# A change to a kernel

A Trainium2 kernel in Tile. Each change is traced through the code before it is run; then its result is given, and at the end why.

## The inputs

From the reference program:

~~~python
kernel_name = 'mk_adaln_d2_jaxref_r8_508d01'
~~~

The reference program's inputs, by name, type and shape:

~~~text
L0_attn_x: float32 [32, 256, 128]
L0_attn_Wq: float32 [128, 128]
L0_attn_bq: float32 [128]
L0_attn_Wk: float32 [128, 128]
L0_attn_bk: float32 [128]
L0_attn_Wv: float32 [128, 128]
L0_attn_bv: float32 [128]
L0_attn_Wo: float32 [128, 128]
L0_attn_bo: float32 [128]
L0_attn_slopes: float32 [16]
L0_ffn_router_weight: float32 [128, 16]
L0_ffn_gate_up_proj: float32 [16, 128, 128]
L0_ffn_gate_up_proj_bias: float32 [16, 128]
L0_ffn_down_proj: float32 [16, 64, 128]
L0_ffn_down_proj_bias: float32 [16, 128]
L0_c: float32 [32, 128]
L0_wmod: float32 [128, 768]
L1_attn_W_query: float32 [16, 128, 8]
L1_attn_W_key: float32 [16, 128, 8]
L1_attn_W_val: float32 [16, 128, 8]
L1_attn_W_out: float32 [16, 8, 128]
L1_ffn_router_w: float32 [16, 128]
L1_ffn_Wg: float32 [16, 128, 64]
L1_ffn_Wu: float32 [16, 128, 64]
L1_ffn_Wd: float32 [16, 64, 128]
L1_ffn_Sg: float32 [128, 256]
L1_ffn_Su: float32 [128, 256]
L1_ffn_Sd: float32 [256, 128]
L1_ffn_shared_gate_w: float32 [128, 1]
L1_c: float32 [32, 128]
L1_wmod: float32 [128, 768]
~~~

## The kernel

This version passes the check below.

~~~python
import math
from contextlib import ExitStack
import concourse.bass as bass
import concourse.tile as tile
from concourse import mybir
from concourse.masks import make_identity
from concourse._compat import with_exitstack
F32 = mybir.dt.float32
U32 = mybir.dt.uint32
AF = mybir.ActivationFunctionType
ALU = mybir.AluOpType
AX = mybir.AxisListType
PSUM = bass.MemoryType.PSUM
B, S, D = 32, 256, 128
H, HD = 16, 8
E, FI, FS = 16, 64, 256
EPS = 1e-5
P = 128
CB = 2
CT = CB * S
NT = CT // P
NCHUNK = B // CB
NQ = S // P
G, J, R = 2, 8, 16
ST, A, W = 4, 2, 32
R_ROW, R_COL = HD, HD + 1
NPAIR = E // 2
ALPHA, LIMIT = 1.702, 7.0
V_BQ, V_BK, V_SQ, V_SK, V_KONE, V_QONE, V_BO, V_BG, V_BU, V_SG = 0, 2, 4, 6, 8, 9, 10, 11, 19, 27
NVEC = 28
@with_exitstack
def two_layers(
    ctx: ExitStack,
    tc: tile.TileContext,
    x: bass.AP,
    cT0: bass.AP,
    cT1: bass.AP,
    wmod0: bass.AP,
    wmod1: bass.AP,
    vecs: bass.AP,
    bv: bass.AP,
    sel: bass.AP,
    wq0: bass.AP,
    wk0: bass.AP,
    wv0: bass.AP,
    wo0: bass.AP,
    wr0: bass.AP,
    wg0: bass.AP,
    wu0: bass.AP,
    wd0: bass.AP,
    bd0: bass.AP,
    wq1: bass.AP,
    wk1: bass.AP,
    wv1: bass.AP,
    wo1: bass.AP,
    wr1: bass.AP,
    wg1: bass.AP,
    wu1: bass.AP,
    wd1: bass.AP,
    sg1: bass.AP,
    su1: bass.AP,
    sd1: bass.AP,
    out: bass.AP,
):
    nc = tc.nc
    scale = 1.0 / math.sqrt(HD)
    const = ctx.enter_context(tc.tile_pool(name="const", bufs=1))
    def loaded(name, src, shape, eng=None):
        t = const.tile(shape, F32, tag=name, name=name)
        (eng or nc.sync).dma_start(t, src)
        return t
    xs = []
    def load_x(c):
        t = const.tile([P, NT, D], F32, tag=f"x{c}", name=f"x{c}")
        nc.sync.dma_start(t, x[c * CB : (c + 1) * CB].rearrange("b (t p) f -> p (b t) f", p=P))
        xs.append(t)
    load_x(0)
    vec = loaded("vec", vecs, [P, NVEC], nc.scalar)
    wq = [loaded("wq0", wq0, [P, G * P])]
    wk = [loaded("wk0", wk0, [P, G * P])]
    wv = [loaded("wv0", wv0, [P, D])]
    bvc = loaded("bvc", bv.rearrange("(p n) -> p n", n=1), [P, 1], nc.scalar)
    wo = [loaded("wo0", wo0, [P, D])]
    wr = [loaded("wr0", wr0, [P, E])]
    for c in range(1, NCHUNK):
        load_x(c)
    sel_sb = loaded("sel", sel, [E, NPAIR * P])
    wg = [loaded("wg0", wg0, [P, E * FI])]
    wu = [loaded("wu0", wu0, [P, E * FI])]
    wd = [loaded("wd0", wd0, [P, NPAIR * D])]
    bd = loaded("bd0", bd0, [E, D])
    wq.append(loaded("wq1", wq1, [P, G * P]))
    wk.append(loaded("wk1", wk1, [P, G * P]))
    wv.append(loaded("wv1", wv1, [P, D]))
    wo.append(loaded("wo1", wo1, [P, D]))
    wr.append(loaded("wr1", wr1, [P, E]))
    wg.append(loaded("wg1", wg1, [P, E * FI]))
    wu.append(loaded("wu1", wu1, [P, E * FI]))
    wd.append(loaded("wd1", wd1, [P, NPAIR * D]))
    sg = loaded("sg1", sg1, [P, FS])
    su = loaded("su1", su1, [P, FS])
    sd = loaded("sd1", sd1, [P, 2, D])
    ident = const.tile([P, P], F32, tag="ident", name="ident")
    make_identity(nc, ident)
    mhalf = const.tile([P, NT], F32, tag="mhalf", name="mhalf")
    nc.gpsimd.memset(mhalf, -0.5)
    pos = const.tile([P, S], F32, tag="pos", name="pos")
    nc.gpsimd.iota(pos, [[1, S]], base=0, channel_multiplier=0, allow_small_or_imprecise_dtypes=True)
    iota_e = const.tile([P, NT, E], F32, tag="iota_e", name="iota_e")
    nc.gpsimd.iota(iota_e, [[0, NT], [1, E]], base=0, channel_multiplier=0, allow_small_or_imprecise_dtypes=True)
    vaug = []
    for i in range(2):
        t = const.tile([P, NT, G * ST, A, W], F32, tag=f"vaug{i}", name=f"vaug{i}")
        nc.gpsimd.memset(t, 0.0)
        for a in range(A):
            nc.gpsimd.memset(t[:, :, :, a, a * R + HD : a * R + HD + 1], 1.0)
        vaug.append(t)
    mpad = []
    for i in range(2):
        t = const.tile([P, G, NQ, J, R], F32, tag=f"mpad{i}", name=f"mpad{i}")
        nc.gpsimd.memset(t, 0.0)
        mpad.append(t)
    bqs = const.tile([P, G], F32, tag="bqs", name="bqs")
    nc.vector.tensor_scalar(
        bqs, vec[:, V_BQ : V_BQ + G], scale, vec[:, V_QONE : V_QONE + 1], ALU.mult, ALU.add
    )
    masks = const.tile([P, A], F32, tag="masks", name="masks")
    nc.vector.tensor_reduce(
        masks, ident.rearrange("p (j a r) -> p a j r", a=A, r=R), AX.XY, ALU.add
    )
    kadd = const.tile([P, G, S], F32, tag="kadd", name="kadd")
    for g in range(G):
        nc.vector.tensor_scalar(
            kadd[:, g, :], pos, vec[:, V_SK + g : V_SK + g + 1], vec[:, V_BK + g : V_BK + g + 1], ALU.mult, ALU.add
        )
    sgw = const.tile([P, P], F32, tag="sgw", name="sgw")
    nc.vector.tensor_copy(sgw, vec[:, V_SG : V_SG + 1].to_broadcast([P, P]))
    mods = []
    with tc.tile_pool(name="mod", bufs=2) as mp, tc.tile_pool(name="modp", bufs=2, space=PSUM) as mpp:
        for l in range(2):
            ct = mp.tile([P, B], F32, tag="ct", name=f"ct{l}")
            nc.scalar.dma_start(ct, (cT0, cT1)[l])
            wm = mp.tile([P, 6 * D], F32, tag="wm", name=f"wm{l}")
            nc.scalar.dma_start(wm, (wmod0, wmod1)[l])
            sig = mp.tile([P, B], F32, tag="sig", name=f"sig{l}")
            nc.scalar.activation(sig, ct, AF.Sigmoid)
            act = mp.tile([P, B], F32, tag="silu", name=f"silu{l}")
            nc.vector.tensor_tensor(act, ct, sig, ALU.mult)
            ps = mpp.tile([P, 6, B], F32, tag="ps", name=f"modps{l}")
            for k in range(6):
                nc.tensor.matmul(
                    ps[:, k, :], wm[:, k * D : (k + 1) * D], act, start=True, stop=True
                )
            m = const.tile([P, 6, B], F32, tag=f"mod{l}", name=f"mod{l}")
            nc.vector.tensor_copy(m, ps)
            for k in (1, 4):
                nc.vector.tensor_scalar(m[:, k, :], m[:, k, :], 1.0, None, ALU.add)
            for k in (2, 5):
                sgn = mp.tile([P, B], F32, tag="sgn", name=f"sgn{l}_{k}")
                nc.vector.tensor_scalar(sgn, m[:, k, :], 0.0, 2.0, ALU.is_ge, ALU.mult)
                neg = mp.tile([P, B], F32, tag="neg", name=f"neg{l}_{k}")
                nc.vector.tensor_scalar(neg, m[:, k, :], -1.0, 0.25, ALU.mult, ALU.max)
                mag = mp.tile([P, B], F32, tag="mag", name=f"mag{l}_{k}")
                nc.vector.tensor_tensor(mag, m[:, k, :], neg, ALU.max)
                nc.vector.scalar_tensor_tensor(m[:, k, :], sgn, -1.0, mag, ALU.add, ALU.mult)
            mods.append(m)
        bop = mpp.tile([P, 1], F32, tag="ps", name="bop")
        nc.tensor.matmul(bop, wo[0], bvc, start=True, stop=True)
        bo = const.tile([P, 1], F32, tag="bo", name="bo")
        nc.vector.tensor_tensor(bo, bop, vec[:, V_BO : V_BO + 1], ALU.add)
    gabo = const.tile([P, B], F32, tag="gabo", name="gabo")
    nc.vector.tensor_scalar(gabo, mods[0][:, 2, :], bo, None, ALU.mult)
    h2s = [const.tile([P, CT], F32, tag=f"h2_{c}", name=f"h2_{c}") for c in range(NCHUNK)]
    scs = [const.tile([P, NT, E], F32, tag=f"sc_{c}", name=f"sc_{c}") for c in range(NCHUNK)]
    def per_seq(t, i):
        return t[:, i * S : (i + 1) * S]
    def normed(c, pools, u):
        work, small, _ = pools
        st = small.tile([P, NT, 6], F32, tag="st", name=f"st{u}")
        mv = small.tile([P, NT, 2], F32, tag="mv", name=f"mv{u}")
        for t in range(NT):
            nc.vector.bn_stats(st[:, t, :], xs[c][:, t, :])
            nc.vector.bn_aggr(mv[:, t, :], st[:, t, :])
        ve = small.tile([P, NT], F32, tag="ve", name=f"ve{u}")
        nc.vector.tensor_scalar(ve, mv[:, :, 1], EPS, None, ALU.add)
        rstd = small.tile([P, NT], F32, tag="rstd", name=f"rstd{u}")
        nc.gpsimd.tensor_tensor(rstd, ve, mhalf, ALU.pow)
        xn = work.tile([P, NT, D], F32, tag="xn", name=f"xn{u}")
        for t in range(NT):
            nc.gpsimd.tensor_scalar(
                xn[:, t, :], xs[c][:, t, :], mv[:, t, 0:1], rstd[:, t : t + 1], ALU.subtract, ALU.mult
            )
        return xn
    def turned(xn, mm, u):
        ps = mm.tile([P, CT], F32, tag="mm", name=f"xnT{u}")
        for t in range(NT):
            nc.tensor.transpose(ps[:, t * P : (t + 1) * P], xn[:, t, :], ident)
        return ps
    def modulated(ps, c, l, k, hT):
        for i in range(CB):
            b = c * CB + i
            nc.scalar.activation(
                per_seq(hT, i),
                per_seq(ps, i),
                AF.Identity,
                bias=mods[l][:, k, b : b + 1],
                scale=mods[l][:, k + 1, b : b + 1],
            )
    def scaled(yT, c, l, k, bias, work, u):
        y2 = work.tile([P, CT], F32, tag="y2", name=f"y2{u}")
        for i in range(CB):
            b = c * CB + i
            nc.scalar.activation(
                per_seq(y2, i),
                per_seq(yT, i),
                AF.Identity,
                bias=0.0 if bias is None else bias[:, b : b + 1],
                scale=mods[l][:, k, b : b + 1],
            )
        return y2
    def returned(y2, mm, u):
        back = mm.tile([P, NT, P], F32, tag="mm", name=f"back{u}")
        for t in range(NT):
            nc.tensor.transpose(back[:, t, :], y2[:, t * P : (t + 1) * P], ident)
        return back
    def added(back, c):
        nc.vector.tensor_tensor(xs[c], back, xs[c], ALU.add)
    def router(lp, c, l, small, u):
        val = small.tile([P, NT, E], F32, tag="val", name=f"val{u}")
        m8 = small.tile([P, NT, 8], F32, tag="m8", name=f"m8{u}")
        i8 = small.tile([P, NT, 8], U32, tag="i8", name=f"i8{u}")
        ix = small.tile([P, NT, 2], F32, tag="ix", name=f"ix{u}")
        def two():
            for t in range(NT):
                nc.vector.max(m8[:, t, :], val[:, t, :])
                nc.vector.max_index(i8[:, t, :], m8[:, t, :], val[:, t, :])
            nc.vector.tensor_copy(ix, i8[:, :, 0:2])
        if l == 0:
            nc.vector.tensor_copy(val, lp)
            two()
            d = small.tile([P, NT, 2], F32, tag="d", name=f"d{u}")
            nc.vector.tensor_tensor(
                d, m8[:, :, 0:2], m8[:, :, 0:1].to_broadcast([P, NT, 2]), ALU.subtract
            )
            top = small.tile([P, NT, 2], F32, tag="top", name=f"top{u}")
            nc.scalar.activation(top, d, AF.Exp)
            yield
        else:
            lg = small.tile([P, NT, E], F32, tag="lg", name=f"lg{u}")
            nc.vector.tensor_copy(lg, lp)
            mx = small.tile([P, NT, 1], F32, tag="mx", name=f"mx{u}")
            nc.vector.tensor_reduce(mx[:, :, 0], lg, AX.X, ALU.max)
            nc.vector.tensor_tensor(lg, lg, mx.to_broadcast([P, NT, E]), ALU.subtract)
            ex = small.tile([P, NT, E], F32, tag="ex", name=f"ex{u}")
            nc.scalar.activation(ex, lg, AF.Exp)
            yield
            sm = small.tile([P, NT, 1], F32, tag="sm", name=f"sm{u}")
            nc.vector.tensor_reduce(sm[:, :, 0], ex, AX.X, ALU.add)
            nc.vector.reciprocal(sm, sm)
            nc.vector.tensor_tensor(val, ex, sm.to_broadcast([P, NT, E]), ALU.mult)
            two()
            top = m8
        yield
        w = small.tile([P, NT, 2], F32, tag="w", name=f"w{u}")
        rs = small.tile([P, NT, 1], F32, tag="rs", name=f"rs{u}")
        nc.vector.tensor_tensor(rs, top[:, :, 0:1], top[:, :, 1:2], ALU.add)
        nc.vector.reciprocal(rs, rs)
        nc.vector.tensor_tensor(w, top[:, :, 0:2], rs.to_broadcast([P, NT, 2]), ALU.mult)
        oh = [small.tile([P, NT, E], F32, tag=f"oh{n}", name=f"oh{n}{u}") for n in range(2)]
        for n in range(2):
            nc.vector.tensor_tensor(
                oh[n], iota_e, ix[:, :, n : n + 1].to_broadcast([P, NT, E]), ALU.is_equal
            )
            nc.gpsimd.tensor_tensor(
                oh[n], oh[n], w[:, :, n : n + 1].to_broadcast([P, NT, E]), ALU.mult
            )
        nc.gpsimd.tensor_tensor(scs[c], oh[0], oh[1], ALU.add)
        yield
    def attention_phase(l):
        et = mybir.EngineType
        with (
            tc.tile_pool(name=f"aw{l}", bufs=2) as work,
            tc.tile_pool(name=f"a1{l}", bufs=1) as once,
            tc.tile_pool(name=f"as{l}", bufs=2) as small,
            tc.tile_pool(name=f"ae{l}", bufs=5) as expp,
            tc.tile_pool(name=f"psc{l}", bufs=3, space=PSUM) as psc,
            tc.tile_pool(name=f"ppv{l}", bufs=1, space=PSUM) as ppv,
            tc.tile_pool(name=f"pmm{l}", bufs=1, space=PSUM) as mm,
            tc.manual_schedule(engines={et.PE, et.Activation, et.DVE, et.Pool}),
        ):
            qas, kas, krs, q2s, exs, pvs, cus, ctxs = {}, {}, {}, {}, {}, {}, {}, {}
            xns, hTs, cxs, y2s, ps, routes = {}, {}, {}, {}, {}, {}
            def unit(t):
                b, w = divmod(t, 4)
                c, w2 = divmod(b, CB * G)
                return c, w2 // G, w2 % G, w // 2, w % 2
            NU = NCHUNK * CB * G * 4
            def single(name):
                return mm.tile([P, CT], F32, tag="mm", name=name)
            def norm_a(c):
                xns[c, 0] = normed(c, (work, small, mm), f"_a{l}_{c}")
            def norm_b(c):
                xns[c, 1] = normed(c, (work, small, mm), f"_b{l}_{c}")
            def turn_a(c):
                ps["ta", c] = turned(xns[c, 0], mm, f"_a{l}_{c}")
            def mod_a(c):
                hTs[c] = once.tile([P, CT], F32, tag="hT", name=f"hT_a{l}_{c}")
                modulated(ps["ta", c], c, l, 0, hTs[c])
            def turn_b(c):
                ps["tb", c] = turned(xns[c, 1], mm, f"_b{l}_{c}")
            def mod_b(c):
                modulated(ps["tb", c], c, l, 3, h2s[c])
            def proj_q(c, g):
                ps["q", c, g] = single(f"qp_{l}_{c}_{g}")
                nc.tensor.matmul(
                    ps["q", c, g], wq[l][:, g * P : (g + 1) * P], hTs[c], start=True, stop=True
                )
            def keep_q(c, g):
                if g == 0:
                    qas[c] = work.tile([P, G, CT], F32, tag="qa", name=f"qa_{l}_{c}")
                to, of = qas[c][:, g, :], ps["q", c, g]
                if l == 0:
                    nc.scalar.activation(to, of, AF.Identity, bias=bqs[:, g : g + 1], scale=scale)
                else:
                    nc.scalar.mul(to, of, scale)
            def proj_k(c, g):
                ps["k", c, g] = single(f"kp_{l}_{c}_{g}")
                nc.tensor.matmul(
                    ps["k", c, g], wk[l][:, g * P : (g + 1) * P], hTs[c], start=True, stop=True
                )
            def keep_k(c, g):
                if g == 0:
                    krs[c] = once.tile([P, G, CT], F32, tag="kr", name=f"kr_{l}_{c}")
                to, of = krs[c][:, g, :], ps["k", c, g]
                if l == 0:
                    nc.vector.tensor_tensor(
                        to.rearrange("p (i s) -> p i s", i=CB),
                        of.rearrange("p (i s) -> p i s", i=CB),
                        kadd[:, g : g + 1, :].to_broadcast([P, CB, S]),
                        ALU.add,
                    )
                else:
                    nc.scalar.copy(to, of)
            def mask_k(c):
                kas[c] = work.tile([P, A, G, CT], F32, tag="ka", name=f"ka_{l}_{c}")
                for a in range(A):
                    nc.gpsimd.tensor_scalar(
                        kas[c][:, a],
                        krs[c],
                        vec[:, V_KONE : V_KONE + 1],
                        masks[:, a : a + 1],
                        ALU.add,
                        ALU.mult,
                    )
            def proj_v(c):
                vp = mm.tile([P, NT, D], F32, tag="mm", name=f"vp_{l}_{c}")
                for t in range(NT):
                    nc.tensor.matmul(
                        vp[:, t, :], hTs[c][:, t * P : (t + 1) * P], wv[l], start=True, stop=True
                    )
                ps["v", c] = vp
            def keep_v(c):
                for a in range(A):
                    nc.vector.tensor_copy(
                        vaug[c % 2][:, :, :, a, a * R : a * R + HD],
                        ps["v", c].rearrange("p t (g a d) -> p t g a d", a=A, d=HD)[:, :, :, a, :],
                    )
            def copy_pv(c, i):
                cus[c, i] = work.tile([P, G, S], F32, tag="cu", name=f"cu_{l}_{c}_{i}")
                nc.scalar.copy(cus[c, i], pvs[c, i])
            def turn_pv(c, i):
                tp = mm.tile([P, NQ * G * J, R], F32, tag="mm", name=f"tp_{l}_{c}_{i}")
                for n in range(NQ):
                    for g in range(G):
                        m = (n * G + g) * J
                        nc.tensor.transpose(
                            tp[:, m : m + J, :].rearrange("p j r -> p (j r)"),
                            cus[c, i][:, g, n * P : (n + 1) * P],
                            ident,
                        )
                ps["tp", c, i] = tp
            def divide(c, i):
                tp = ps["tp", c, i]
                rec = small.tile([P, NQ * G * J, 1], F32, tag="rec", name=f"rec_{l}_{c}_{i}")
                nc.vector.reciprocal(rec, tp[:, :, HD : HD + 1])
                cx = work.tile([P, NQ * G * J, HD], F32, tag="cx", name=f"cx_{l}_{c}_{i}")
                nc.vector.tensor_tensor(
                    cx, tp[:, :, 0:HD], rec.to_broadcast([P, NQ * G * J, HD]), ALU.mult
                )
                cxs[c, i] = cx
            def turn_ctx(c, i):
                ps["c", c, i] = single(f"cT_{l}_{c}_{i}")
                for n in range(NQ):
                    nc.tensor.transpose(
                        ps["c", c, i][:, n * P : (n + 1) * P],
                        cxs[c, i][:, n * G * J : (n + 1) * G * J].rearrange("p g d -> p (g d)"),
                        ident,
                    )
            def keep_ctx(c, i):
                if i == 0:
                    ctxs[c] = once.tile([P, CT], F32, tag="ctxT", name=f"ctxT_{l}_{c}")
                nc.scalar.copy(per_seq(ctxs[c], i), ps["c", c, i][:, :S])
            def proj_o(c):
                ps["y", c] = single(f"yT_{l}_{c}")
                nc.tensor.matmul(ps["y", c], wo[l], ctxs[c], start=True, stop=True)
            def scale_o(c):
                bias = gabo if l == 0 else None
                y2s[c] = scaled(ps["y", c], c, l, 2, bias, once, f"_a{l}_{c}")
            def turn_o(c):
                ps["b", c] = returned(y2s[c], mm, f"_a{l}_{c}")
            def add_o(c):
                added(ps["b", c], c)
            def logits(c):
                lp = mm.tile([P, NT, E], F32, tag="mm", name=f"lp_{l}_{c}")
                for t in range(NT):
                    nc.tensor.matmul(
                        lp[:, t, :], h2s[c][:, t * P : (t + 1) * P], wr[l], start=True, stop=True
                    )
                routes[c] = router(lp, c, l, small, f"_a{l}_{c}")
            def route(c):
                next(routes[c], None)
            def turn_max(c, i):
                pm = single(f"mT_{l}_{c}_{i}")
                for g in range(G):
                    for n in range(NQ):
                        nc.tensor.transpose(
                            pm[:, g * S + n * P : g * S + (n + 1) * P],
                            mpad[i][:, g, n].rearrange("p j r -> p (j r)"),
                            ident,
                        )
                ps["m", c, i] = pm
            def shift_q(c, i):
                q2 = work.tile([P, G, S], F32, tag="q2", name=f"q2_{l}_{c}_{i}")
                nc.vector.tensor_tensor(
                    q2,
                    ps["m", c, i].rearrange("p (g s) -> p g s", g=G),
                    qas[c][:, :, i * S : (i + 1) * S],
                    ALU.add,
                )
                q2s[c, i] = q2
            on_pe = {
                0: (proj_v, 1),
                1: (turn_pv, -1, 1),
                2: (turn_ctx, -1, 1),
                3: (proj_o, -1),
                4: (turn_o, -1),
                5: (turn_a, 2),
                6: (turn_max, 0, 1),
                7: (proj_k, 2, 0),
                8: (proj_k, 2, 1),
                9: (turn_pv, 0, 0),
                10: (turn_ctx, 0, 0),
                11: (turn_b, -1),
                12: (logits, -1),
                13: (proj_q, 2, 0),
                14: (turn_max, 1, 0),
                15: (proj_q, 2, 1),
            }
            on_others = {
                0: [(keep_q, 1, 1), (mask_k, 1)],
                1: [(copy_pv, -1, 1), (keep_v, 1)],
                2: [(divide, -1, 1)],
                3: [(keep_ctx, -1, 1), (norm_a, 2)],
                4: [(scale_o, -1)],
                5: [(add_o, -1)],
                6: [(mod_a, 2), (norm_b, -1)],
                7: [(shift_q, 0, 1)],
                8: [(keep_k, 2, 0)],
                9: [(copy_pv, 0, 0), (keep_k, 2, 1)],
                10: [(divide, 0, 0)],
                11: [(keep_ctx, 0, 0)],
                12: [(mod_b, -1)],
                13: [(route, -1)],
                14: [(route, -1), (keep_q, 2, 0)],
                15: [(shift_q, 1, 0), (route, -1)],
            }
            def do(t, what, dc, *rest):
                c = t // 16 + dc
                if 0 <= c < NCHUNK:
                    what(c, *rest)
            def maxima_parts(t):
                c, i, s, a, half = unit(t)
                sc = psc.tile([P, 2, NQ * S], F32, tag="sc", name=f"s1_{l}_{t}")
                todo = []
                for n in range(NQ):
                    for jj in range(2):
                        r = slice((2 * half + jj) * W, (2 * half + jj + 1) * W)
                        q0 = i * S + n * P
                        todo.append(
                            (
                                sc[:, jj, n * S : (n + 1) * S],
                                qas[c][r, s, q0 : q0 + P],
                                kas[c][r, a, s, i * S : (i + 1) * S],
                            )
                        )
                def after():
                    to = mpad[i][:, s, :, 4 * half + a : 4 * half + a + 3 : 2, R_ROW]
                    nc.vector.tensor_reduce(
                        to.rearrange("p n j -> p j n"),
                        sc.rearrange("p j (n s) -> p j n s", n=NQ),
                        AX.X,
                        ALU.max,
                        negate=True,
                    )
                return todo, after
            def weigh_parts(t):
                c, i, s, a, half = unit(t)
                half = 1 - half
                sc = psc.tile([P, 2, NQ * S], F32, tag="sc", name=f"s2_{l}_{t}")
                todo = []
                for n in range(NQ):
                    for jj in range(2):
                        r = slice((2 * half + jj) * W, (2 * half + jj + 1) * W)
                        k0 = i * S + n * P
                        todo.append(
                            (
                                sc[:, jj, n * S : (n + 1) * S],
                                kas[c][r, a, s, k0 : k0 + P],
                                q2s[c, i][r, s, :],
                            )
                        )
                def after():
                    ex = expp.tile([P, 2, NQ * S], F32, tag="ex", name=f"ex_{l}_{t}")
                    nc.scalar.activation(ex, sc, AF.Exp)
                    exs[t] = ex
                return todo, after
            def values(t):
                c, i, s, a, _ = unit(t)
                if s == 0 and a == 0:
                    pvs[c, i] = ppv.tile([P, G, S], F32, tag="pv", name=f"pv_{l}_{c}_{i}")
                for n in range(NQ):
                    for j in range(ST):
                        ex = exs[t if j < 2 else t - 1]
                        nc.tensor.matmul(
                            pvs[c, i][j * W : (j + 1) * W, s, :],
                            vaug[c % 2][:, i * NQ + n, s * ST + j, a, :],
                            ex[:, j % 2, n * S : (n + 1) * S],
                            start=(a == 0 and n == 0),
                            stop=(a == 1 and n == NQ - 1),
                        )
            AHEAD = 10
            for c in range(2):
                norm_a(c)
                turn_a(c)
                mod_a(c)
                if c == 0:
                    for g in range(G):
                        proj_k(c, g)
                        keep_k(c, g)
                        proj_q(c, g)
                        keep_q(c, g)
                    mask_k(c)
                    proj_v(c)
                    keep_v(c)
            for t in range(-AHEAD, NU + 16):
                m1, after1 = maxima_parts(t + AHEAD) if t + AHEAD < NU else ([], None)
                m2, after2 = weigh_parts(t) if 0 <= t < NU else ([], None)
                for n in range(NQ):
                    for out_, lhs, rhs in m1[2 * n : 2 * n + 2] + m2[2 * n : 2 * n + 2]:
                        nc.tensor.matmul(out_, lhs, rhs, start=True, stop=True)
                for stage in on_others[t % 16]:
                    do(t, *stage)
                if after1:
                    after1()
                if after2:
                    after2()
                if 2 <= t <= NU and t % 2 == 0:
                    values(t - 1)
                do(t, *on_pe[t % 16])
    def expert_phase(l):
        with (
            tc.tile_pool(name=f"fw{l}", bufs=2) as work,
            tc.tile_pool(name=f"fe{l}", bufs=3) as ew,
            tc.tile_pool(name=f"pgu{l}", bufs=2, space=PSUM) as pgu,
            tc.tile_pool(name=f"po{l}", bufs=1, space=PSUM) as po,
            tc.tile_pool(name=f"pfm{l}", bufs=1, space=PSUM) as mm,
        ):
            pools = (work, None, mm)
            def up(wt, p, c, tag, u):
                ps = pgu.tile([P, CT], F32, tag=tag, name=f"{tag}{u}")
                nc.tensor.matmul(ps, wt[:, p * P : (p + 1) * P], h2s[c], start=True, stop=True)
                return ps
            def weight(p, scT, u):
                ps = pgu.tile([P, CT], F32, tag="bc", name=f"bc{u}")
                nc.tensor.matmul(ps, sel_sb[:, p * P : (p + 1) * P], scT, start=True, stop=True)
                return ps
            def pair_clamped(c, p, scT, u):
                gp = up(wg[0], p, c, "g", u)
                upp = up(wu[0], p, c, "u", u)
                bc = weight(p, scT, u)
                g1 = ew.tile([P, CT], F32, tag="g1", name=f"g1{u}")
                nc.vector.tensor_scalar(
                    g1, gp, vec[:, V_BG + p : V_BG + p + 1], LIMIT, ALU.add, ALU.min
                )
                s = ew.tile([P, CT], F32, tag="s", name=f"s{u}")
                nc.scalar.activation(s, g1, AF.Sigmoid, scale=ALPHA)
                u1 = ew.tile([P, CT], F32, tag="u1", name=f"u1{u}")
                nc.scalar.activation(u1, upp, AF.Identity, bias=vec[:, V_BU + p : V_BU + p + 1])
                nc.gpsimd.tensor_scalar(u1, u1, LIMIT, -LIMIT, ALU.min, ALU.max)
                nc.gpsimd.tensor_tensor(s, g1, s, ALU.mult)
                a = ew.tile([P, CT], F32, tag="a", name=f"a{u}")
                nc.vector.scalar_tensor_tensor(a, u1, 1.0, s, ALU.add, ALU.mult)
                nc.vector.tensor_tensor(a, bc, a, ALU.mult)
                return a
            def gated(wgt, wut, c, p, u):
                gp = up(wgt, p, c, "g", u)
                upp = up(wut, p, c, "u", u)
                s = ew.tile([P, CT], F32, tag="s", name=f"s{u}")
                nc.scalar.activation(s, gp, AF.Sigmoid)
                a = ew.tile([P, CT], F32, tag="a", name=f"a{u}")
                nc.vector.tensor_tensor(a, gp, s, ALU.mult)
                nc.vector.tensor_tensor(a, upp, a, ALU.mult)
                return a
            def pair_gated(c, p, scT, u):
                bc = weight(p, scT, u)
                a = gated(wg[1], wu[1], c, p, u)
                nc.vector.tensor_tensor(a, bc, a, ALU.mult)
                return a
            for c in range(NCHUNK):
                u = f"_f{l}_{c}"
                sp = mm.tile([P, CT], F32, tag="mm", name=f"sp{u}")
                for t in range(NT):
                    nc.tensor.transpose(sp[:E, t * P : (t + 1) * P], scs[c][:, t, :], ident)
                scT = work.tile([E, CT], F32, tag="scT", name=f"scT{u}")
                nc.scalar.copy(scT, sp[:E, :])
                oT = po.tile([P, CT], F32, tag="oT", name=f"oT{u}")
                if l == 0:
                    nc.tensor.matmul(oT, bd, scT, start=True, stop=False)
                else:
                    zp = pgu.tile([P, CT], F32, tag="bc", name=f"zp{u}")
                    nc.tensor.matmul(zp, sgw, h2s[c], start=True, stop=True)
                    z = work.tile([P, CT], F32, tag="z", name=f"z{u}")
                    nc.scalar.activation(z, zp, AF.Sigmoid)
                    for n in range(FS // P):
                        a = gated(sg, su, c, n, f"{u}_s{n}")
                        nc.gpsimd.tensor_tensor(a, a, z, ALU.mult)
                        nc.tensor.matmul(oT, sd[:, n, :], a, start=(n == 0), stop=False)
                for p in range(NPAIR):
                    a = (pair_clamped if l == 0 else pair_gated)(c, p, scT, f"{u}_{p}")
                    nc.tensor.matmul(
                        oT, wd[l][:, p * D : (p + 1) * D], a, start=False, stop=(p == NPAIR - 1)
                    )
                added(returned(scaled(oT, c, l, 5, None, work, u), mm, u), c)
                if l == 1:
                    nc.sync.dma_start(
                        out[c * CB : (c + 1) * CB].rearrange("b (t p) f -> p (b t) f", p=P), xs[c]
                    )
    for l in range(2):
        attention_phase(l)
        expert_phase(l)
def _laid_out(d):
    import numpy as np
    f = {k: np.asarray(v) for k, v in d.items()}
    c = np.ascontiguousarray
    def heads(w):
        o = np.zeros((w.shape[0], G, J, R), np.float32)
        o[..., :HD] = w.reshape(w.shape[0], G, J, HD)
        return o.reshape(w.shape[0], G * P)
    def rows(v):
        return heads(v[None]).reshape(G, P).T
    def at(r, v):
        o = np.zeros((J, R, G), np.float32)
        o[:, r, :] = np.broadcast_to(v, (H,)).reshape(G, J).T
        return o.reshape(P, G)
    def down(w):
        return c(w.reshape(NPAIR, 2 * FI, D).transpose(1, 0, 2)).reshape(P, NPAIR * D)
    def wide(w):
        return c(w.transpose(1, 0, 2)).reshape(D, -1)
    vec = np.zeros((P, NVEC), np.float32)
    vec[:, V_BQ : V_BQ + G] = rows(f["L0_attn_bq"])
    vec[:, V_BK : V_BK + G] = rows(f["L0_attn_bk"])
    vec[:, V_SQ : V_SQ + G] = at(R_ROW, f["L0_attn_slopes"])
    vec[:, V_SK : V_SK + G] = at(R_COL, f["L0_attn_slopes"])
    vec[:, V_KONE] = at(R_ROW, np.float32(1))[:, 0]
    vec[:, V_QONE] = at(R_COL, np.float32(1))[:, 0]
    vec[:, V_BO] = f["L0_attn_bo"]
    gub = f["L0_ffn_gate_up_proj_bias"]
    vec[:, V_BG : V_BG + NPAIR] = gub[:, ::2].reshape(NPAIR, P).T
    vec[:, V_BU : V_BU + NPAIR] = gub[:, 1::2].reshape(NPAIR, P).T
    vec[:, V_SG] = f["L1_ffn_shared_gate_w"][:, 0]
    sel = np.zeros((NPAIR, 2, FI, E), np.float32)
    for p in range(NPAIR):
        for e in range(2):
            sel[p, e, :, 2 * p + e] = 1.0
    gu = f["L0_ffn_gate_up_proj"]
    return {
        "x": c(f["L0_attn_x"]),
        "cT0": c(f["L0_c"].T),
        "cT1": c(f["L1_c"].T),
        "wmod0": c(f["L0_wmod"]),
        "wmod1": c(f["L1_wmod"]),
        "vecs": vec,
        "bv": c(f["L0_attn_bv"]),
        "sel": c(sel.reshape(NPAIR * P, E).T),
        "wq0": heads(c(f["L0_attn_Wq"].T)),
        "wk0": heads(c(f["L0_attn_Wk"].T)),
        "wv0": c(f["L0_attn_Wv"].T),
        "wo0": c(f["L0_attn_Wo"].T),
        "wr0": c(f["L0_ffn_router_weight"]),
        "wg0": wide(gu[:, :, ::2]),
        "wu0": wide(gu[:, :, 1::2]),
        "wd0": down(f["L0_ffn_down_proj"]),
        "bd0": c(f["L0_ffn_down_proj_bias"]),
        "wq1": heads(wide(f["L1_attn_W_query"])),
        "wk1": heads(wide(f["L1_attn_W_key"])),
        "wv1": wide(f["L1_attn_W_val"]),
        "wo1": c(f["L1_attn_W_out"].reshape(H * HD, D)),
        "wr1": c(f["L1_ffn_router_w"].T),
        "wg1": wide(f["L1_ffn_Wg"]),
        "wu1": wide(f["L1_ffn_Wu"]),
        "wd1": down(f["L1_ffn_Wd"]),
        "sg1": c(f["L1_ffn_Sg"]),
        "su1": c(f["L1_ffn_Su"]),
        "sd1": c(f["L1_ffn_Sd"].reshape(2, P, D).transpose(1, 0, 2)),
    }
def kernel(**inputs):
    import concourse.bacc as _bacc
    import concourse.tile as _tile
    from concourse import mybir as _mybir
    from concourse.bass_utils import run_bass_kernel_spmd as _run
    nc = _bacc.Bacc("TRN2", target_bir_lowering=False, num_devices=1)
    arrays, args = {}, {}
    for name, a in _laid_out(inputs).items():
        arrays[f"in_{name}_dram"] = a
        args[name] = nc.dram_tensor(
            f"in_{name}_dram", a.shape, _mybir.dt.from_np(a.dtype), kind="ExternalInput"
        ).ap()
    args["out"] = nc.dram_tensor("out_0_dram", (B, S, D), F32, kind="ExternalOutput").ap()
    with _tile.TileContext(nc) as tc:
        two_layers(tc, **args)
    r = _run(nc, [arrays], core_ids=[0])
    return r.results[0]["out_0_dram"]
~~~

## The check

Each version is built for the chip and then run in the instruction-level simulator with its race detector on. The run must end, and the outputs must be finite and agree with the reference within bounds. A version can fail by a data race, a semaphore race, a deadlock, NaN or inf, wrong values, a read of memory that it has not written, or a refusal by the build. The simulator fills memory that was never written with NaN and refuses most reads of bytes that still belong to an earlier tile. Tile gives a tile its slot at its first write; tiles of one tag take their slots in the order in which the code first writes them, while other ready work may be reordered; a deadlock over slots is found when the kernel is built.

## Change 1, to the kernel above

~~~diff
--- before.py
+++ after.py
@@ -283,7 +283,8 @@
             tc.tile_pool(name=f"a1{l}", bufs=1) as once,
             tc.tile_pool(name=f"as{l}", bufs=2) as small,
             tc.tile_pool(name=f"ae{l}", bufs=5) as expp,
-            tc.tile_pool(name=f"psc{l}", bufs=3, space=PSUM) as psc,
+            tc.tile_pool(name=f"ps1{l}", bufs=2, space=PSUM) as ps1,
+            tc.tile_pool(name=f"ps2{l}", bufs=2, space=PSUM) as ps2,
             tc.tile_pool(name=f"ppv{l}", bufs=1, space=PSUM) as ppv,
             tc.tile_pool(name=f"pmm{l}", bufs=1, space=PSUM) as mm,
             tc.manual_schedule(engines={et.PE, et.Activation, et.DVE, et.Pool}),
@@ -480,7 +481,7 @@
                     what(c, *rest)
             def maxima_parts(t):
                 c, i, s, a, half = unit(t)
-                sc = psc.tile([P, 2, NQ * S], F32, tag="sc", name=f"s1_{l}_{t}")
+                sc = ps1.tile([P, 2, NQ * S], F32, tag="s1", name=f"s1_{l}_{t}")
                 todo = []
                 for n in range(NQ):
                     for jj in range(2):
@@ -506,22 +507,19 @@
             def weigh_parts(t):
                 c, i, s, a, half = unit(t)
                 half = 1 - half
-                sc = psc.tile([P, 2, NQ * S], F32, tag="sc", name=f"s2_{l}_{t}")
+                scs2 = []
                 todo = []
                 for n in range(NQ):
+                    sc = ps2.tile([P, 2, S], F32, tag="s2", name=f"s2_{l}_{t}_{n}")
+                    scs2.append(sc)
                     for jj in range(2):
                         r = slice((2 * half + jj) * W, (2 * half + jj + 1) * W)
                         k0 = i * S + n * P
-                        todo.append(
-                            (
-                                sc[:, jj, n * S : (n + 1) * S],
-                                kas[c][r, a, s, k0 : k0 + P],
-                                q2s[c, i][r, s, :],
-                            )
-                        )
+                        todo.append((sc[:, jj, :], kas[c][r, a, s, k0 : k0 + P], q2s[c, i][r, s, :]))
                 def after():
-                    ex = expp.tile([P, 2, NQ * S], F32, tag="ex", name=f"ex_{l}_{t}")
-                    nc.scalar.activation(ex, sc, AF.Exp)
+                    ex = expp.tile([P, NQ, 2, S], F32, tag="ex", name=f"ex_{l}_{t}")
+                    for n in range(NQ):
+                        nc.scalar.activation(ex[:, n], scs2[n], AF.Exp)
                     exs[t] = ex
                 return todo, after
             def values(t):
@@ -534,7 +532,7 @@
                         nc.tensor.matmul(
                             pvs[c, i][j * W : (j + 1) * W, s, :],
                             vaug[c % 2][:, i * NQ + n, s * ST + j, a, :],
-                            ex[:, j % 2, n * S : (n + 1) * S],
+                            ex[:, n, j % 2, :],
                             start=(a == 0 and n == 0),
                             stop=(a == 1 and n == NQ - 1),
                         )
@@ -568,26 +566,42 @@
                     values(t - 1)
                 do(t, *on_pe[t % 16])
     def expert_phase(l):
+        et = mybir.EngineType
         with (
             tc.tile_pool(name=f"fw{l}", bufs=2) as work,
             tc.tile_pool(name=f"fe{l}", bufs=3) as ew,
+            tc.tile_pool(name=f"fa{l}", bufs=5) as aw,
+            tc.tile_pool(name=f"fb{l}", bufs=2) as bw,
+            tc.tile_pool(name=f"fd{l}", bufs=3, space=bass.MemoryType.DRAM) as dram,
             tc.tile_pool(name=f"pgu{l}", bufs=2, space=PSUM) as pgu,
-            tc.tile_pool(name=f"po{l}", bufs=1, space=PSUM) as po,
-            tc.tile_pool(name=f"pfm{l}", bufs=1, space=PSUM) as mm,
+            tc.tile_pool(name=f"po{l}", bufs=2, space=PSUM) as po,
+            tc.tile_pool(name=f"pfm{l}", bufs=2, space=PSUM) as mm,
+            tc.manual_schedule(engines={et.PE, et.Activation, et.DVE, et.Pool}),
         ):
-            pools = (work, None, mm)
+            scTs, bcs, zs, oTs, acts, y2s = {}, {}, {}, {}, {}, {}
+            def spread(c):
+                u = f"_f{l}_{c}"
+                sp = mm.tile([P, CT], F32, tag="mm", name=f"sp{u}")
+                for t in range(NT):
+                    nc.tensor.transpose(sp[:E, t * P : (t + 1) * P], scs[c][:, t, :], ident)
+                scT = bw.tile([E, CT], F32, tag="scT", name=f"scT{u}")
+                nc.scalar.copy(scT, sp[:E, :])
+                rows = dram.tile([E, CT], F32, tag="rows", name=f"rows{u}")
+                nc.sync.dma_start(rows, scT)
+                bc = bw.tile([P, NPAIR, CT], F32, tag="bc", name=f"bc{u}")
+                for e in range(2):
+                    nc.sync.dma_start(
+                        bc[e * FI : (e + 1) * FI],
+                        rows.rearrange("(p e) t -> e p t", e=2)[e].partition_broadcast(FI),
+                    )
+                scTs[c], bcs[c] = scT, bc
             def up(wt, p, c, tag, u):
                 ps = pgu.tile([P, CT], F32, tag=tag, name=f"{tag}{u}")
                 nc.tensor.matmul(ps, wt[:, p * P : (p + 1) * P], h2s[c], start=True, stop=True)
                 return ps
-            def weight(p, scT, u):
-                ps = pgu.tile([P, CT], F32, tag="bc", name=f"bc{u}")
-                nc.tensor.matmul(ps, sel_sb[:, p * P : (p + 1) * P], scT, start=True, stop=True)
-                return ps
-            def pair_clamped(c, p, scT, u):
+            def pair_clamped(c, p, u):
                 gp = up(wg[0], p, c, "g", u)
                 upp = up(wu[0], p, c, "u", u)
-                bc = weight(p, scT, u)
                 g1 = ew.tile([P, CT], F32, tag="g1", name=f"g1{u}")
                 nc.vector.tensor_scalar(
                     g1, gp, vec[:, V_BG + p : V_BG + p + 1], LIMIT, ALU.add, ALU.min
@@ -596,55 +610,88 @@
                 nc.scalar.activation(s, g1, AF.Sigmoid, scale=ALPHA)
                 u1 = ew.tile([P, CT], F32, tag="u1", name=f"u1{u}")
                 nc.scalar.activation(u1, upp, AF.Identity, bias=vec[:, V_BU + p : V_BU + p + 1])
+                nc.gpsimd.tensor_tensor(s, g1, s, ALU.mult)
                 nc.gpsimd.tensor_scalar(u1, u1, LIMIT, -LIMIT, ALU.min, ALU.max)
-                nc.gpsimd.tensor_tensor(s, g1, s, ALU.mult)
-                a = ew.tile([P, CT], F32, tag="a", name=f"a{u}")
-                nc.vector.scalar_tensor_tensor(a, u1, 1.0, s, ALU.add, ALU.mult)
-                nc.vector.tensor_tensor(a, bc, a, ALU.mult)
-                return a
-            def gated(wgt, wut, c, p, u):
+                def rest():
+                    a = aw.tile([P, CT], F32, tag="a", name=f"a{u}")
+                    nc.vector.scalar_tensor_tensor(a, u1, 1.0, s, ALU.add, ALU.mult)
+                    nc.vector.tensor_tensor(a, bcs[c][:, p, :], a, ALU.mult)
+                    return a
+                return rest
+            def gated(wgt, wut, c, p, by, u):
                 gp = up(wgt, p, c, "g", u)
                 upp = up(wut, p, c, "u", u)
                 s = ew.tile([P, CT], F32, tag="s", name=f"s{u}")
                 nc.scalar.activation(s, gp, AF.Sigmoid)
-                a = ew.tile([P, CT], F32, tag="a", name=f"a{u}")
-                nc.vector.tensor_tensor(a, gp, s, ALU.mult)
-                nc.vector.tensor_tensor(a, upp, a, ALU.mult)
-                return a
-            def pair_gated(c, p, scT, u):
-                bc = weight(p, scT, u)
-                a = gated(wg[1], wu[1], c, p, u)
-                nc.vector.tensor_tensor(a, bc, a, ALU.mult)
-                return a
-            for c in range(NCHUNK):
+                s2 = ew.tile([P, CT], F32, tag="s2", name=f"s2{u}")
+                nc.gpsimd.tensor_tensor(s2, s, by, ALU.mult)
+                def rest():
+                    a = aw.tile([P, CT], F32, tag="a", name=f"a{u}")
+                    nc.vector.tensor_tensor(a, gp, s2, ALU.mult)
+                    nc.vector.tensor_tensor(a, upp, a, ALU.mult)
+                    return a
+                return rest
+            def first(c):
                 u = f"_f{l}_{c}"
-                sp = mm.tile([P, CT], F32, tag="mm", name=f"sp{u}")
-                for t in range(NT):
-                    nc.tensor.transpose(sp[:E, t * P : (t + 1) * P], scs[c][:, t, :], ident)
-                scT = work.tile([E, CT], F32, tag="scT", name=f"scT{u}")
-                nc.scalar.copy(scT, sp[:E, :])
                 oT = po.tile([P, CT], F32, tag="oT", name=f"oT{u}")
+                oTs[c] = oT
                 if l == 0:
-                    nc.tensor.matmul(oT, bd, scT, start=True, stop=False)
+                    nc.tensor.matmul(oT, bd, scTs[c], start=True, stop=False)
                 else:
-                    zp = pgu.tile([P, CT], F32, tag="bc", name=f"zp{u}")
+                    zp = pgu.tile([P, CT], F32, tag="g", name=f"zp{u}")
                     nc.tensor.matmul(zp, sgw, h2s[c], start=True, stop=True)
                     z = work.tile([P, CT], F32, tag="z", name=f"z{u}")
                     nc.scalar.activation(z, zp, AF.Sigmoid)
-                    for n in range(FS // P):
-                        a = gated(sg, su, c, n, f"{u}_s{n}")
-                        nc.gpsimd.tensor_tensor(a, a, z, ALU.mult)
-                        nc.tensor.matmul(oT, sd[:, n, :], a, start=(n == 0), stop=False)
-                for p in range(NPAIR):
-                    a = (pair_clamped if l == 0 else pair_gated)(c, p, scT, f"{u}_{p}")
-                    nc.tensor.matmul(
-                        oT, wd[l][:, p * D : (p + 1) * D], a, start=False, stop=(p == NPAIR - 1)
-                    )
-                added(returned(scaled(oT, c, l, 5, None, work, u), mm, u), c)
+                    zs[c] = z
+            shared = list(range(-(FS // P), 0)) if l else []
+            pairs = [(c, p) for c in range(NCHUNK) for p in shared + list(range(NPAIR))]
+            of_chunk = len(pairs) // NCHUNK
+            LAG = 3
+            def begin(c, p):
+                u = f"_f{l}_{c}_{p + 2}"
+                if p < 0:
+                    n = p + FS // P
+                    acts[c, p] = gated(sg, su, c, n, zs[c], u)
+                elif l == 0:
+                    acts[c, p] = pair_clamped(c, p, u)
+                else:
+                    acts[c, p] = gated(wg[1], wu[1], c, p, bcs[c][:, p, :], u)
+            def middle(c, p):
+                acts[c, p] = acts[c, p]()
+            def end(c, p):
+                w = sd[:, p + FS // P, :] if p < 0 else wd[l][:, p * D : (p + 1) * D]
+                nc.tensor.matmul(
+                    oTs[c],
+                    w,
+                    acts[c, p],
+                    start=(l == 1 and p == shared[0]),
+                    stop=(p == NPAIR - 1),
+                )
+                if p == NPAIR - 1:
+                    y2s[c] = scaled(oTs[c], c, l, 5, None, work, f"_f{l}_{c}")
+            def finish(c):
+                added(returned(y2s[c], mm, f"_f{l}_{c}"), c)
                 if l == 1:
                     nc.sync.dma_start(
                         out[c * CB : (c + 1) * CB].rearrange("b (t p) f -> p (b t) f", p=P), xs[c]
                     )
+            spread(0)
+            for n in range(len(pairs) + LAG + 2):
+                if n < len(pairs):
+                    c, p = pairs[n]
+                    if n % of_chunk == 0:
+                        first(c)
+                    begin(c, p)
+                if 1 <= n <= len(pairs):
+                    middle(*pairs[n - 1])
+                if n < len(pairs):
+                    if n % of_chunk == 1 and c + 1 < NCHUNK:
+                        spread(c + 1)
+                if LAG <= n < len(pairs) + LAG:
+                    end(*pairs[n - LAG])
+                m = n - LAG - 2
+                if m >= 0 and m % of_chunk == of_chunk - 1:
+                    finish(pairs[m][0])
     for l in range(2):
         attention_phase(l)
         expert_phase(l)
~~~

### Trace

1. The diff in order.
- Attention pools: `psc` (3 bufs) becomes `ps1` (2) and `ps2` (2).
- `maxima_parts`: same tile shape, now in `ps1`, tag `s1`.
- `weigh_parts`: one `[P, 2, NQ * S]` tile becomes two `[P, 2, S]` tiles, one per n. `ex` becomes `[P, NQ, 2, S]` and takes two Exp activations.
- `values`: the index becomes `ex[:, n, j % 2, :]`.
- `expert_phase`: manual schedule, new pools `aw`, `bw` and `dram`, two bufs for `po` and `mm`. The `sel_sb` matmul becomes a DRAM round trip in `spread`. The work is pipelined as begin/middle/end/finish with LAG 3.

2. PSUM space in attention. An `s1` tile is 2*512*4 = 4096 bytes, two banks, times 2 = 4 banks. An `s2` tile is 2*256*4 = 2048 bytes, one bank, times 2 = 2. `pv` takes 1 and `mm` takes 1. The total is 8 of 8, so it fits. In the expert phase, `g` and `u` at 2 each give 4, `oT` 2 and `mm` 2, again 8.

3. SBUF space in the expert phase. For l=0: `y2` 4 KiB, `g1`/`s`/`u1` 18, `a` 10, `scT` 4, `bc` 32, which is 68 KiB. The attention phase, whose SBUF sizes are unchanged, holds `work` 38, `once` 10, `ex` 20 and a few KiB of `small`, about 70 KiB or more on the same constants. The expert phase is no larger. For l=1 it is 8+12+10+36 = 66 KiB.

4. Layout of `ex`. Is the index consistent between the Exp and `values`? The tile `scs2[n]` holds `[key, jj, query]` for key block n, `nc.scalar.activation(ex[:, n], scs2[n], AF.Exp)` stores it at `[n, jj, :]`, and `values` reads `ex[:, n, j % 2, :]`, 256 columns against `vaug` block `i * NQ + n`. The old index `ex[:, j % 2, n * S : (n + 1) * S]` meant the same element, so the values agree. Both halves are written before any read.

5. Slots of `s2`. Trip t writes n=0 in slot 0 and n=1 in slot 1. Both are read by the activations in `after2` of the same trip, before trip t+1 writes them in code order. `todo` has four entries and the slice `m2[2 * n : 2 * n + 2]` picks tile n. No cycle forms here.

6. Which banks do adjacent matmuls write? Take t=0: `unit(0)` gives half=0, and `weigh_parts` flips it to 1. For jj=0, `r` = slice(64, 96); for jj=1, `r` = slice(96, 128). The stationary operand `kas[c][r, a, s, k0 : k0 + P]` and the moving operand `q2s[c, i][r, s, :]` start at partition 64 and then 96, K=32, so these are row tiles 64 and 96. Both outputs cover all 128 partitions: `sc[:, 0, :]` is bytes 0 to 1023 of the tile and `sc[:, 1, :]` is bytes 1024 to 2047. The tile is one 2048-byte bank, so two different row tiles write the same bank in all four quadrants, back to back.

7. Did the earlier layout separate them? The old output was `sc[:, jj, n * S : (n + 1) * S]` in a tile with 2048 bytes per jj, so jj=0 lay in one bank and jj=1 in the next. The two n of one jj shared a bank but came from the same row tile. `maxima_parts` keeps that layout. The hunk in `weigh_parts` therefore swaps the axis that shares a bank, from n to jj.

8. Does anything order the two writes? The loop issues `m1[0]`, `m1[1]`, `m2[0]`, `m2[1]`, then the n=1 four. `m2[0]` and `m2[1]` are neighbours on the tensor queue with no other instruction between. The Trainium skill's PSUM page states that different row tiles may not access one bank at the same time, that software must synchronise them, and that two such writes into one bank and quadrant raise `PSUM_COLLISION` (measured at 4 or more fp32 columns; here 256). Its TensorE page says matmuls on distinct row groups run concurrently, with starts about 4 ns apart. Tile gives two tensor instructions queue order only, which is not enough across row tiles. `start=True` adds no wait. This hazard is present in every trip 0 <= t < NU: at t=1, `unit(1)` has half=1, flipped to 0, giving rows 0 and 32 into one bank.

9. `values` matmuls contract all 128 partitions and split only by output column tile, `pvs[c, i][j * W : (j + 1) * W, s, :]`. Different column tiles may share a bank on disjoint partitions, so that part is clean.

10. Expert slot order, l=1. `zp` also uses tag `g`. At n=10 the order is g(9), zp, g(10) over two slots. zp takes g(8)'s slot, freed by `middle` at n=9. g(10) may take g(9)'s slot, whose last reader is `middle(*pairs[9])`, later in the code at n=10. Does this cycle? That reader is on the vector engine; `gated` puts nothing on that engine in `begin`, and its inputs `gp(9)`, `upp(9)` and `s2` were issued at n=9. The tensor engine pauses and the vector engine proceeds, so no cycle appears if engines keep only their own order.

11. Other rotations. For l=0, g(n) needs the `g1` read of n-2, earlier. `bc(c+1)` is written at n=8c+1 into `bc(c-1)`'s slot, last read by `middle` at n=8c. `oT(c+2)` starts at 8c+16, after `scaled` of c at 8c+10. `a` has five slots and is consumed two trips after its write. `sp` and `back` rotate over two `mm` slots with reads earlier in the code.

12. `spread`: `rows` is written whole from `scT`, then read as `"(p e) t -> e p t"` at e, giving `[8, 512]` broadcast over 64 partitions into `bc[e * FI : (e + 1) * FI]`. Row 2p+e reaches half e of pair p, as `sel` did. Tile tracks the DRAM tile. Pool operands `s`, `by`, `g1` and `u1` are all in SBUF, so they are legal. For l=1 the accumulation starts at `p == shared[0]` = -2; for l=0 it starts with `bd`.

13. Weighing. The row-tile pair in one `s2` bank is met from the first weighing matmuls of layer 0, long before any expert code runs. Values, space and slots otherwise close; the slot question of step 10 is only a residual risk. The forecast is that the race detector reports a PSUM bank conflict between the jj=0 and jj=1 writes.

Verdict before the run: it fails with a data race (chance of passing: 6 in 100).

### Result

The version failed with a data race.

~~~text
PsumBankConflict: PSUM bank conflict (core 0): PE WRITE(s2_0_0_0_468) and the earlier PE WRITE(s2_0_0_0_468) both use PSUM bank 4, partitions 0-31, and nothing orders them: the earlier instruction is PE instruction #80 and engine PE is only synchronized with PE instructions through #72. PSUM collision: two Tensor Engine matmuls from different row tiles (stationary operands at SBUF partitions 64 and 96, tiling mode 32x128) write the same PSUM bank quadrant (partitions 0-127 and 0-127) without ordering. The PE array runs different row tiles of one tiling mode concurrently; on trn2 this is NRT error 1004 (PSUM_COLLISION) at 4 or more fp32 columns per matmul and silently wrong sums at 1-2 columns.
Prior Instruction I-472 :  PE Matmult out=[dt.float32@s2_0_0_0_468_set:[[512, 128], [1, 256]]] in=[dt.float32@q2_0_0_0_462_set+32768:[[512, 32], [1, 256]], dt.float32@ka_0_0_347_set+131072:[[2048, 32], [1, 128]]] start_tensor_calc=True stop_tensor_calc=True tile_size=(32, 128) tile_position=(64, 0) 
Current Instruction I-473 :  PE Matmult out=[dt.float32@s2_0_0_0_468_set+256:[[512, 128], [1, 256]]] in=[dt.float32@q2_0_0_0_462_set+49152:[[512, 32], [1, 256]], dt.float32@ka_0_0_347_set+196608:[[2048, 32], [1, 128]]] start_tensor_calc=True stop_tensor_calc=True tile_size=(32, 128) tile_position=(96, 0)  update:S[PE_49]+=4
~~~

## Trying a fix

Steps 6 to 8 found it: I-472 at tile_position (64, 0) and I-473 at (96, 0), offset 256, are the two jj writes of `s2_0_0_0` into PSUM bank 4, with PE ordered only through #72. Each jj needs its own bank; grouping tiles by jj supplies that without extra waits.

~~~diff
--- before.py
+++ after.py
@@ -508,17 +508,19 @@
                 c, i, s, a, half = unit(t)
                 half = 1 - half
-                scs2 = []
+                scs2 = [
+                    ps2.tile([P, NQ, S], F32, tag="s2", name=f"s2_{l}_{t}_{jj}") for jj in range(2)
+                ]
                 todo = []
                 for n in range(NQ):
-                    sc = ps2.tile([P, 2, S], F32, tag="s2", name=f"s2_{l}_{t}_{n}")
-                    scs2.append(sc)
                     for jj in range(2):
                         r = slice((2 * half + jj) * W, (2 * half + jj + 1) * W)
                         k0 = i * S + n * P
-                        todo.append((sc[:, jj, :], kas[c][r, a, s, k0 : k0 + P], q2s[c, i][r, s, :]))
+                        todo.append(
+                            (scs2[jj][:, n, :], kas[c][r, a, s, k0 : k0 + P], q2s[c, i][r, s, :])
+                        )
                 def after():
-                    ex = expp.tile([P, NQ, 2, S], F32, tag="ex", name=f"ex_{l}_{t}")
-                    for n in range(NQ):
-                        nc.scalar.activation(ex[:, n], scs2[n], AF.Exp)
+                    ex = expp.tile([P, 2, NQ, S], F32, tag="ex", name=f"ex_{l}_{t}")
+                    for jj in range(2):
+                        nc.scalar.activation(ex[:, jj], scs2[jj], AF.Exp)
                     exs[t] = ex
                 return todo, after
@@ -533,5 +535,5 @@
                             pvs[c, i][j * W : (j + 1) * W, s, :],
                             vaug[c % 2][:, i * NQ + n, s * ST + j, a, :],
-                            ex[:, n, j % 2, :],
+                            ex[:, j % 2, n, :],
                             start=(a == 0 and n == 0),
                             stop=(a == 1 and n == NQ - 1),
~~~

Each `s2` tile now receives one row tile, and its next use waits for the Exp that read both n blocks. Two tiles of 2048 bytes still fill two banks, so attention stays at eight. `values` follows the new `ex` order. The build passed, so no slot deadlock showed; the remaining risk is the expert pipeline, whose run the first fault hid, chiefly its DRAM broadcast. Passing is likely. Chance of passing: 88 in 100.

The patched version passed the check.

The pass confirms that the two jj writes no longer share a bank, and that the expert code runs cleanly in the simulator; the patched version was not run on a chip. The patch cures the fault and adds no wait between the two row tiles. "Without extra waits" above is too broad: the jj=1 matmul of key block 0 now waits for the second Exp of the trip before, for which in change 1 only the matmuls of key block 1 waited. It keeps the `ps1`/`ps2` split and two Exp activations, but gives up the cut by n: each Exp now needs both key blocks, so no Exp can start before the n=1 matmuls of its row tile, as the n=0 Exp of change 1 could.

## Why change 1 failed

The Trainium skill's PSUM page gives the deciding rule: different row tiles may not write one bank at the same time, and software must order them; queue order is not enough. Before the change, `sc[:, jj, n * S : (n + 1) * S]` gave each jj its own 2048 bytes, so only the two n of one row tile shared a bank. A chip would be affected too: the message names NRT error 1004 at 4 or more fp32 columns per matmul, and each matmul here writes 256.

The trace in hindsight. Steps 6 to 8 decided it.

Step 11 is too general in "`bc(c+1)` is written at n=8c+1 into `bc(c-1)`'s slot, last read by `middle` at n=8c", "`oT(c+2)` starts at 8c+16" and "`scaled` of c at 8c+10": these hold for l=0 only. For l=1 `of_chunk` is 10. `bc(c+1)` is written at 10c+1, and `bc(c-1)` is last read at 10c-1, by the Pool multiply with `by` in `begin` and not by `middle`. The tile() call of `oT(c+2)` is at 10c+20, its first write is the matmul in `end` at 10c+23, and `scaled` of c is at 10c+12. The order is safe in both layers.

The slot question that step 10 left open is settled: a deadlock over slots is found when the kernel is built, and the build refused neither version.

To carry over. When a score tile is re-cut so that a different axis shares a 2 KiB PSUM bank, check which stationary start partitions write that bank: matmuls from different row tiles of one tiling mode that write the same bank and quadrant need an ordering beyond the queue's, or separate banks, whether or not they are neighbours.
